# A change to a kernel

A Trainium2 kernel in raw Bass. Each change is traced through the code before it is run; then its result is given, and at the end why.

## The inputs

The reference program's inputs, by name, type and shape:

~~~text
x: float32 [4, 256, 256]
ctx_512: float32 [4, 256, 64]
L0_attn_Wq: float32 [256, 256]
L0_attn_bq: float32 [256]
L0_attn_Bq: float32 [16, 256]
L0_attn_Aq: float32 [256, 16]
L0_attn_Wk: float32 [256, 256]
L0_attn_bk: float32 [256]
L0_attn_Bk: float32 [16, 256]
L0_attn_Ak: float32 [256, 16]
L0_attn_Wv: float32 [256, 256]
L0_attn_bv: float32 [256]
L0_attn_Bv: float32 [16, 256]
L0_attn_Av: float32 [256, 16]
L0_attn_Wo: float32 [256, 256]
L0_attn_bo: float32 [256]
L0_attn_Bo: float32 [16, 256]
L0_attn_Ao: float32 [256, 16]
L0_xattn_Wq: float32 [2048, 256]
L0_xattn_w_kc_q: float32 [16, 128, 192]
L0_xattn_w_kc_kv: float32 [16, 128, 64]
L0_xattn_W_qr: float32 [16, 192, 64]
L0_xattn_W_kr: float32 [16, 64, 64]
L0_xattn_Wo: float32 [256, 2048]
L0_ffn_w_gate: float32 [1024, 256]
L0_ffn_w_up: float32 [1024, 256]
L0_ffn_w_down: float32 [256, 1024]
L0_ffn_ln_weight: float32 [1024]
L1_attn_qkv_w: float32 [768, 256]
L1_attn_qkv_b: float32 [768]
L1_attn_out_w: float32 [256, 256]
L1_attn_out_b: float32 [256]
L1_attn_alibi_slopes: float32 [16]
L1_ffn_gate_w: float32 [8, 256]
L1_ffn_w1: float32 [8, 128, 256]
L1_ffn_w2: float32 [8, 256, 128]
L1_ffn_w3: float32 [8, 128, 256]
L1_ffn_ws1: float32 [128, 256]
L1_ffn_ws2: float32 [256, 128]
L1_ffn_ws3: float32 [128, 256]
~~~

## The kernel

This version passes the check below. Parts that the changes do not touch are left out, as marked.

~~~python
from contextlib import ExitStack
import numpy as np
import concourse.bass as bass
from concourse import mybir
F32 = mybir.dt.float32
F32R = mybir.dt.float32r
BF16 = mybir.dt.bfloat16
U32 = mybir.dt.uint32
ALU = mybir.AluOpType
ACT = mybir.ActivationFunctionType
AX = mybir.AxisListType
P = 128
# ... lines 13 to 18 left out
BANK = 512
HALF = TOK // BANK
# ... lines 21 to 50 left out
def permanent_buffers(c):
    nc = c.nc
    c.ps = c.ctx.enter_context(nc.psum_tensor("ps", [P, 8, BANK], F32))
# ... lines 54 to 56 left out
    c.identb = c.sbuf("identb", [P, P], BF16)
    c.fw = c.sbuf("fw", [P, 3, DT * FFN])
    c.wb = c.sbuf("wb", [P, 3, DT * FFN], BF16)
# ... lines 60 to 70 left out
    pool.memset(c.kflat[first:first + 32, :].bitcast(F32), TWO_ONES).then_inc(cleared.sem, 1)
class FirstLoads:
    def __init__(self, c, st):
        nc = c.nc
        self.c, self.rank = c, c.io["L0_B"].shape[1]
        self.pt = st.enter_context(nc.sbuf_tensor("a0_pt", [P, 2 * QT * 4 * SEQ], F32))
        self.raw = self.pt[:, 0:2 * DT * DIM].rearrange("p (w t o) -> p w t o", w=2, t=DT)
        self.lb, self.la = (self.pt[0:self.rank, k * 4 * DIM:(k + 1) * 4 * DIM].rearrange("r (w d) -> r w d", w=4)
                            for k in (1, 2))
        self.wvo = st.enter_context(nc.sbuf_tensor("lora_wvo", [P, 2, DT, DIM], F32))
        self.x_in = [c.counter("x_in"), c.counter("x_in1")]
        self.w_in = [c.counter(f"lora_in{w}") for w in range(2)]
        self.const_in = c.counter("const_in")
        self.cast, self.prod, self.fold = c.counter("ident_cast"), c.counter("lora_prod"), c.counter("lora_fold")
    def load_weight(self, sp, w):
        sp.dma_start((self.raw if w < 2 else self.wvo)[:, w % 2, :, :],
                     self.c.io["L0_WT"][w].rearrange("(t p) o -> p t o", p=P)).then_inc(self.w_in[w // 2].sem, 16)
    def load_x(self, sp, half):
        sp.dma_start(self.c.x[:, half * TT // 2:(half + 1) * TT // 2, :],
                     self.c.io["x"][half * BANK:(half + 1) * BANK].rearrange("(t p) d -> p t d", p=P))\
            .then_inc(self.x_in[half].sem, 16)
    def sync(self, sp):
        self.load_x(sp, 0)
        self.load_weight(sp, 0)
        self.load_weight(sp, 1)
        self.load_x(sp, 1)
        self.load_weight(sp, 2)
        self.load_weight(sp, 3)
    def scalar(self, act):
        act.dma_start(self.c.ident[:, :], self.c.io["ident"]).then_inc(self.const_in.sem, 16)
        act.dma_start(self.lb, self.c.io["L0_B"].rearrange("w r d -> r w d")).then_inc(self.const_in.sem, 16)
        act.dma_start(self.la, self.c.io["L0_AT"].rearrange("w r d -> r w d")).then_inc(self.const_in.sem, 16)
    def products(self, pe, first):
        if first == 0:
            pe.wait_ge(self.const_in.sem, 48)
        for w in range(first, first + 2):
            la = self.la[:, w, :]
            if w < 2:
                la = la.rearrange("r (o h d) -> r o d h", o=2, d=16)
            for t in range(DT):
                mm = pe.matmul(self.c.ps[:, 4 + w, t * DIM:(t + 1) * DIM], self.lb[:, w, t * P:(t + 1) * P],
                               la, start=True, stop=True)
            mm.then_inc(self.prod.sem, 1)
    def cast_identity(self, dve):
        dve.wait_ge(self.const_in.sem, 48)
        dve.tensor_copy(self.c.identb[:, :], self.c.ident[:, :]).then_inc(self.cast.sem, 1)
    def folded(self, dve, w, tile):
        if w >= 2:
            dve.wait_ge(self.w_in[1].sem, 32)
# ... lines 120 to 125 stand in the diff
        stats = st.enter_context(nc.sbuf_tensor(f"{name}_stats", [P, TT, 6], F32))
        mv = st.enter_context(nc.sbuf_tensor(f"{name}_mv", [P, TT, 2], F32))
        std = st.enter_context(nc.sbuf_tensor(f"{name}_std", [P, TT], F32))
        rstd = st.enter_context(nc.sbuf_tensor(f"{name}_rstd", [P, TT], F32))
        stats_done, mv_done, var_done = c.counter("ln_stats"), c.counter("ln_mv"), c.counter("ln_var")
        std_done, rstd_done = c.counter("ln_std"), c.counter("ln_rstd")
        xn_done, tr_done, ev_done = c.counter("ln_xn"), c.counter("ln_tr"), c.counter("ln_ev")
        HT = TT // 2
        def some(half):
            return slice(half * HT, (half + 1) * HT)
        def tiles(half):
            return range(half * HT, (half + 1) * HT)
        with nc.Block() as block:
            @block.vector
            def _(dve):
                def statistics(half):
                    for t in tiles(half):
                        dve.bn_stats(stats[:, t, :], c.x[:, t, :]).then_inc(stats_done.sem, 1)
                    for t in tiles(half):
                        dve.wait_ge(stats_done.sem, stats_done.at(t + 1))
                        dve.bn_aggr(mv[:, t, :], stats[:, t, :]).then_inc(mv_done.sem, 1)
                    dve.wait_ge(mv_done.sem, mv_done.at((half + 1) * HT))
                    dve.tensor_scalar(std[:, some(half)], mv[:, some(half), 1], LN_EPS, None, ALU.add)\
                        .then_inc(var_done.sem, 1)
                def normalised(half):
                    dve.wait_ge(std_done.sem, std_done.at(half + 1))
                    dve.reciprocal(rstd[:, some(half)], std[:, some(half)]).then_inc(rstd_done.sem, 1)
                    dve.wait_ge(rstd_done.sem, rstd_done.at(half + 1))
                    for t in tiles(half):
                        dve.tensor_scalar(c.xn[:, t, :], c.x[:, t, :], mv[:, t, 0:1], rstd[:, t:t + 1],
                                          ALU.subtract, ALU.mult).then_inc(xn_done.sem, 1)
                statistics(0)
                statistics(1)
                normalised(0)
                normalised(1)
                if want_t:
                    for k in (1, 3):
                        dve.wait_ge(tr_done.sem, tr_done.at(k + 1))
                        dve.tensor_copy(c.xnT[:, k % 2, (k // 2) * BANK:(k // 2 + 1) * BANK],
                                        c.ps[:, k, :]).then_inc(ev_done.sem, 1)
            @block.scalar
            def _(act):
                for half in range(2):
                    act.wait_ge(var_done.sem, var_done.at(half + 1))
                    act.activation(std[:, some(half)], std[:, some(half)], ACT.Sqrt).then_inc(std_done.sem, 1)
                if want_t:
                    for k in (0, 2):
                        act.wait_ge(tr_done.sem, tr_done.at(k + 1))
                        act.activation(c.xnT[:, k % 2, (k // 2) * BANK:(k // 2 + 1) * BANK],
                                       c.ps[:, k, :], ACT.Copy).then_inc(ev_done.sem, 1)
            if beside is not None:
# ... lines 177 to 185 stand in the diff
                            if k % 2 == 0:
                                pe.wait_ge(xn_done.sem, xn_done.at(t + 1))
                            mm = pe.transpose(c.ps[:, k, j * P:(j + 1) * P],
                                              c.xn[:, t, (k % 2) * P:(k % 2 + 1) * P], c.ident[:, :])
                        mm.then_inc(tr_done.sem, 1)
            @block.sync
            def _(sp):
                sp.wait_ge(xn_done.sem, xn_done.at(TT))
                if want_t:
                    sp.wait_ge(ev_done.sem, ev_done.at(4))
        for s, n in ((stats_done, TT), (mv_done, TT), (var_done, 2), (std_done, 2), (rstd_done, 2),
                     (xn_done, TT), (tr_done, 4 if want_t else 0), (ev_done, 4 if want_t else 0)):
            s.done(n)
def store_part(sp, w, part, dst, parts, stored):
    for k, p in enumerate(((0, 0, 0, 1, 1, 2), (0, 1, 2, 0, 1, 0))[w]):
        if p == part:
            sp.dma_start(dst[:, k], parts[:, part, :]).then_inc(stored.sem, 16)
def attention_block(c, st, name, wqk_in, wvo, bias_io, alibi=False, first=None, scales=None, late_loads=None, last_loads=None):
    nc, io = c.nc, c.io
    HD, HEADS, GROUPS = 16, 16, 4
    N = BATCH * GROUPS
    S_ROWS = TERMS * HD + (6 if alibi else 0)
    T_ROWS = S_ROWS + 2
    UNITS = 3 if alibi else 4
    LAG, TLAG = 4, 3
    MAXR = 4 * 2
    SCALE = 0.25
    NG = 2 * DT * HALF
    HT = TT // 2
    wv, wo = wvo[:, 0], wvo[:, 1]
    ORDER = ((0, 0, 0), (0, 1, 1), (1, 1, 2), (1, 0, 0))
    with ExitStack() as tmp:
        def sb(n, shape, dt=F32):
            return tmp.enter_context(nc.sbuf_tensor(f"{name}_{n}", shape, dt))
        stats, mv = sb("stats", [P, TT, 6]), sb("mv", [P, TT, 2])
        std, rstd = sb("std", [P, TT]), sb("rstd", [P, TT])
        parts = sb("parts", [P, 2, DT, 3, TOK], BF16)
        rest = sb("rest", [P, 2, BANK])
        bcol, bv, bo = sb("bcol", [P, 2, DT]), sb("bv", [P, DT]), sb("bo", [P, DIM])
        bvb, nmr = sb("bvb", [P, DT, P]), sb("nmr", [P, HT])
        vs = sb("vs", [P, TT, HEADS, SCOLS])
        pt = (first.pt if first is not None else sb("pt", [P, 2 * QT * 4 * SEQ]))[:, :]\
            .rearrange("p (i t n) -> p i t n", i=2, t=QT)
        one8 = sb("one8", [P, 4 * QT])
        nm = sb("nm", [P, ITEMS, 4 * QT])
        nms = sb("nms", [P, ITEMS, 2, 4 * QT], BF16)
        mT = sb("mT", [MAXR, ITEMS, SEQ], BF16)
        rec, on = sb("rec", [P, TT, HEADS]), sb("on", [P, 2, HEADS, HD])
        onT = sb("onT", [P, 2, DT, P])
        maskb = c.maskb if alibi else None
# ... lines 236 to 265 left out
        def half_cols(half):
            return slice(half * BANK, (half + 1) * BANK)
# ... lines 268 to 277 left out
        with nc.Block() as block:
            @block.sync
            def _(sp):
# ... lines 281 to 312 left out
                sp.dma_start(bo[:, :], io[bias_io][3:4, :].broadcast_to([P, DIM])).then_inc(bias_in.sem, 16)
# ... lines 314 to 370 left out
            def _(dve):
# ... lines 372 to 422 left out
                def quotients(t):
# ... lines 424 to 429 left out
                    dve.tensor_tensor(on[:, t % 2, :, :], bank[:, :, 0:HD],
                                      rec[:, t, :].unsqueeze(2).broadcast_to([P, HEADS, HD]), ALU.mult)\
# ... lines 432 to 495 left out
            def _(act):
# ... lines 497 to 540 left out
                def exponentials(n, kt):
# ... lines 542 to 545 left out
                    act.activation(pt[:, n % 2, kt, 0:banks * BANK],
# ... lines 547 to 562 left out
                for dt in range(DT):
                    act.activation(bvb[:, dt, :], bv[:, dt:dt + 1].broadcast_to([P, P]), ACT.Copy).then_inc(bvb_done.sem, 1)
# ... lines 565 to 625 left out
            def _(pe):
# ... lines 627 to 686 left out
                def causal_scores(n, u, bank):
# ... lines 688 to 694 left out
                    pe.matmul(diagonal, c.identb[:, :],
# ... lines 696 to 700 left out
                def max_transpose(n):
# ... lines 702 to 708 left out
                    for qt in range(QT):
                        mm = pe.matmul(c.ps[0:MAXR, 7, qt * P:(qt + 1) * P],
                                       rows.rearrange("p (r t) -> p t r", t=QT)[:, qt, :], c.identb[:, :],
# ... lines 712 to 730 left out
                def causal_scores_t(n, kt):
                    width = SEQ if kt == 0 else P
                    for head in range(0, 4, BANK // width):
                        heads = range(head, head + BANK // width)
# ... lines 735 to 741 left out
                        mm = pe.matmul(diagonal, c.identb[:, :],
# ... lines 743 to 909 left out
def attention_stage(c, name, hd, shared_k, scale, v, scr_q, scr_k, av_all, alibi=False):
# ... lines 911 to 921 left out
    with ExitStack() as st:
# ... lines 923 to 953 left out
        with nc.Block() as block:
            @block.sync
            def _(sp):
                with sp.Fori(0, N_ITER) as it:
                    for i in range(ITEMS):
                        n = it * ITEMS + i
                        toks = bass.ds(seq_of(it, i) * SEQ, SEQ)
                        hg = i % per_seq
                        sp.wait_ge(st_done.sem, st_done.at(2 * n + 2))
                        for dst, scr, heads in ((qs, scr_q, 4), (ks, scr_k, NK)):
                            sp.dma_start(dst[0:rows, i, :, :], scr[heads * hg:heads * (hg + 1), :, :, toks]
                                         .rearrange("h k d q -> (k d) h q")).then_inc(in_q[i].sem, 16)
            @block.gpsimd
            def _(pool):
                pool.memset(vs[:, :, :, :, :], 1.0).then_inc(filled.sem, 1)
                pool.memset(one8[:, :], 1.0).then_inc(filled.sem, 1)
                pool.wait_ge(filled.sem, filled.at(2))
                with pool.Fori(0, N_ITER) as it:
                    for i in range(ITEMS):
                        n = it * ITEMS + i
                        pool.wait_ge(av_done.sem, av_done.at(n + 1))
                        pool.wait_ge(filled.sem, filled.at(1))
                        hg = i % per_seq
                        pool.tensor_copy(vs[:, i, :, :, 0:hd],
                                         v[:, bass.ds(seq_of(it, i) * QT, QT), hg * NK * hd:(hg + 1) * NK * hd]
                                         .rearrange("p t (h d) -> p t h d", h=NK)).then_inc(v_in.sem, 1)
                        pool.wait_ge(mx_done.sem, mx_done.at(UNITS * n + UNITS))
                        pool.tensor_tensor(nms[:, i, 0, :], nm[:, i, :], one8[:, :], ALU.mult)\
                            .then_inc(nh_done.sem, 1)
                        pool.wait_ge(nh_done.sem, nh_done.at(n + 1))
                        pool.tensor_tensor(nms[:, i, 1, :], nm[:, i, :], nms[:, i, 0, :],
                                           ALU.subtract).then_inc(nl_done.sem, 1)
# ... lines 986 to 1018 left out
            def _(act):
# ... lines 1020 to 1026 left out
                def exponentials(it, i, kt):
# ... lines 1028 to 1031 left out
                    act.activation(pt[:, i % 2, kt, 0:banks * BANK],
# ... lines 1033 to 1045 left out
            def _(pe):
# ... lines 1047 to 1063 left out
                def causal_scores(i, u, bank):
# ... lines 1065 to 1070 left out
                    pe.matmul(diagonal, c.identb[:, :],
                              maskb[:, 0, 0:len(heads) * P].rearrange("p (h k) -> p h k", k=P),
                              start=False, stop=True, skip_group_check=True).then_inc(s_done.sem, 1)
                def max_transpose(it, i):
# ... lines 1075 to 1078 left out
                    pe.matmul(c.ps[0:MAXR, 7, 0:P], nms[:, i, :, :].rearrange("p a b -> p (a b)"),
                              c.identb[:, :], start=True, stop=True).then_inc(tr_done.sem, 1)
# ... lines 1081 to 1100 left out
                def causal_scores_t(i, kt):
                    width = SEQ if kt == 0 else P
                    for first in range(0, 4, BANK // width):
                        heads = range(first, first + BANK // width)
# ... lines 1105 to 1110 left out
                        mm = pe.matmul(diagonal, c.identb[:, :],
# ... lines 1112 to 1162 left out
def normalise_stage(c, st, name, groups, hd, av_all, wo, bias_io, beside=None):
    nc, io = c.nc, c.io
    heads = 4 * groups
    nb = groups * P // BANK
    with ExitStack() as tmp:
# ... lines 1168 to 1181 left out
        with nc.Block() as block:
# ... lines 1183 to 1214 left out
            def _(dve):
                def residual(t):
                    dve.wait_ge(y_done.sem, y_done.at(t + 1))
                    dve.tensor_tensor(c.x[:, t, :], c.ps[:, 6 + t % 2, 0:DIM], c.x[:, t, :], ALU.add)\
                        .then_inc(x_done.sem, 1)
                if wo is not None:
                    dve.wait_ge(xb_done.sem, xb_done.at(1))
                for t in range(TT):
                    dve.wait_ge(tr_done.sem, tr_done.at(t + 1))
                    dve.reciprocal(rec[:, t, :], out_view(t)[:, :, hd:hd + 1].squeeze(2)).then_inc(rec_done.sem, 1)
                    dve.wait_ge(rec_done.sem, rec_done.at(t + 1))
                    dve.tensor_tensor(on[:, t, :, :], out_view(t)[:, :, 0:hd],
                                      rec[:, t, :].unsqueeze(2).broadcast_to([P, heads, hd]), ALU.mult)\
                        .then_inc(on_done.sem, 1)
                    if wo is None:
                        dve.wait_ge(on_done.sem, on_done.at(t + 1))
                        dve.tensor_tensor(c.x[:, t, :], on[:, t, :, :].rearrange("p h d -> p (h d)"),
                                          c.x[:, t, :], ALU.add).then_inc(x_done.sem, 1)
                    elif t >= 2:
                        residual(t - 2)
                if wo is not None:
                    residual(TT - 2)
                    residual(TT - 1)
            if wo is not None:
                @block.sync
                def _(sp):
                    sp.dma_start(bo[:, :], io[bias_io][3:4, :].broadcast_to([P, DIM])).then_inc(bias_in.sem, 16)
                    if beside is not None:
                        beside(sp)
                @block.gpsimd
                def _(pool):
                    pool.wait_ge(bias_in.sem, bias_in.at(16))
                    pool.tensor_tensor(c.x[:, :, :], c.x[:, :, :],
                                       bo[:, :].unsqueeze(1).broadcast_to([P, TT, DIM]), ALU.add)\
                        .then_inc(xb_done.sem, 1)
                @block.scalar
                def _(act):
                    for t in range(TT):
                        act.wait_ge(t2_done.sem, t2_done.at(t + 1))
                        act.activation(onT[:, :, t * P:(t + 1) * P],
                                       c.ps[:, 4 + t % 2, 0:DIM].rearrange("p (t n) -> p t n", t=DT),
                                       ACT.Copy).then_inc(onT_done.sem, 1)
# ... lines 1257 to 1265 left out
class WeightScales:
# ... lines 1267 to 1274 left out
    def part(self, j):
        return self.c.fw[:, j // 4, j % 4 * BANK:(j % 4 + 1) * BANK]
    def loads(self, sp, j):
        if j >= 4:
            sp.wait_ge(self.summed.sem, j - 3)
        sp.dma_start(self.part(j), self.c.io["f_w"][j // 4, :, j % 4 * BANK:(j % 4 + 1) * BANK])\
# ... lines 1281 to 1283 left out
    def scalar(self, act, j):
        act.wait_ge(self.w_in[j % 4].sem, self.w_in[j % 4].at(16 * (j // 4 + 1)))
        act.activation(self.c.wb[:, j // 4, j % 4 * BANK:(j % 4 + 1) * BANK], self.part(j), ACT.Abs,
# ... lines 1287 to 1328 left out
def mla_stage(c):
    nc, io = c.nc, c.io
    with ExitStack() as st:
# ... lines 1332 to 1343 left out
        qcs = sb("qcs", [P, HALF, 3, 2, BANK])
# ... lines 1345 to 1392 left out
        def half_cols(half):
            return slice(half * BANK, (half + 1) * BANK)
        def seq_cols(b):
            return slice(b * SEQ, (b + 1) * SEQ)
        with nc.Block() as block:
            @block.sync
            def _(sp):
                def copy_queries(p, half):
                    for h in range(2):
                        sp.wait_ge(q_hi.sem, 4 * p + 2 * half + h + 1)
                        sp.dma_start(q2[0:R, h, half_cols(half)].bitcast(F32),
                                     qs[rows(h), h, half_cols(half)].bitcast(F32)).then_inc(q2_in[half].sem, 16)
                sp.wait_ge(k_hi.sem, k_hi.at(1))
                sp.dma_start(kHH[CTX:P, :].bitcast(F32), kHH[0:CTX, :].bitcast(F32)).then_inc(k_copied.sem, 16)
                sp.wait_ge(k_lo.sem, k_lo.at(1))
                sp.dma_start(kLL[CTX:P, :].bitcast(F32), kLL[0:CTX, :].bitcast(F32)).then_inc(k_copied.sem, 16)
                sp.dma_start(kLt[0:CTX, :].bitcast(F32), kLL[0:CTX, :].bitcast(F32)).then_inc(k_copied.sem, 16)
                for p in range(PAIRS):
                    if p + 1 < PAIRS:
                        sp.wait_ge(turned.sem, turned.at(p + 1))
                        c.mla.load_k(sp, p + 1)
                        sp.wait_ge(folded.sem, p + 1)
                        c.mla.load_a(sp, p + 1)
                    copy_queries(p, 0)
                    if p + 1 < PAIRS:
                        sp.wait_ge(n_done.sem, p + 1)
                        c.mla.load_n(sp, p + 1)
                    copy_queries(p, 1)
            @block.gpsimd
            def _(pool):
                def by_seq(a):
                    return a.rearrange("p (b t) d -> p b (t d)", t=QT)
                def table(k):
                    return tabk[:, k, :].unsqueeze(1).broadcast_to([P, BATCH, QT * CTX])
# ... lines 1427 to 1436 left out
                for p in range(PAIRS):
                    pool.wait_ge(stt.sem, 4 * p + 2)
                    for k in range(3):
# ... lines 1440 to 1445 left out
                        pool.tensor_scalar(c.wb[:, k, p * CHUNK:(p + 1) * CHUNK], w, 1.0, None, ALU.min)\
# ... lines 1447 to 1449 left out
            def _(dve):
                def rotate(p, k):
                    half, tile = k // 3, TILE_ORDER[k % 3]
                    dve.wait_ge(qb.sem, 6 * p + k + 1)
                    for cs in range(2):
                        dve.tensor_tensor(
                            qcs[:, half, tile, cs, :].rearrange("p (b q) -> p b q", q=SEQ),
                            c.ps[:, QB_BANKS[k], :].rearrange("p (b q) -> p b q", q=SEQ),
                            tab[:, cs, tile, :].unsqueeze(1).broadcast_to([P, 2, SEQ]), ALU.mult)\
# ... lines 1459 to 1897 left out
class AlibiRows:
    STEPS = 10
    def __init__(self, c, st, hd, scale):
# ... lines 1901 to 1907 left out
        self.maskf = sb("maskf", [P, 2, BANK])
        self.step, self.loaded, self.filled = c.counter("at_alibi"), c.counter("at_alibi_in"), c.counter("at_fill_in")
    def moves(self, sp):
        c, loaded = self.c, self.loaded
        sp.dma_start(self.slope[:, 0:1], c.io["slopes"]).then_inc(loaded.sem, 16)
        sp.dma_start(self.pos[:, :], c.io["pos"].broadcast_to([16, SEQ])).then_inc(loaded.sem, 16)
# ... lines 1914 to 1924 left out
    def split(self, dve):
# ... lines 1926 to 1928 left out
        dve.tensor_copy(parts[:, 3:6, :], self.pos[:, :].unsqueeze(1).broadcast_to([16, 3, SEQ])).then_inc(step.sem, 1)
# ... lines 1930 to 1932 left out
        dve.tensor_copy(wide[:, 0, :], self.slope[:, 1:2].broadcast_to([16, SEQ])).then_inc(step.sem, 1)
# ... lines 1934 to 1942 left out
def ffn_stages(c):
    nc, io = c.nc, c.io
    with ExitStack() as st:
        wb, mean = c.wb, c.fmean
        layer_norm(c, "ln3", want_t=False)
# ... lines 1948 to 1952 left out
        xqT = sb("xqT", [P, DT, TOK], BF16)
        h = sb("h", [P, TT, FFN])
        sg = sb("sg", [P, 2, FFN])
        a_s, q_s, tr, ev = c.counter("f_a"), c.counter("f_q"), c.counter("f_tr"), c.counter("f_ev")
        gu, silu, hd = c.counter("f_gu"), c.counter("f_silu"), c.counter("f_h")
        sq = c.counter("f_sq")
        ssq = sb("ssq", [P, TT])
        junk = sb("junk", [P, FFN])
        def bank16(k):
            return c.ps[:, k, :].bitcast(BF16)
        alibi = AlibiRows(c, st, 16, 0.25)
        with nc.Block() as block:
            @block.sync
            def _(sp):
                w_in = c.counter("a1_w_in")
                for k in range(4):
                    sp.dma_start(c.a1_w[:, k, :, :], io["L1_WT"][k].rearrange("(t p) o -> p t o", p=P))\
                        .then_inc(w_in.sem, 16)
                alibi.moves(sp)
                sp.wait_ge(w_in.sem, 64)
            @block.vector
            def _(dve):
                dve.tensor_reduce(amax[:, :], c.xn[:, :, :], AX.X, ALU.max, apply_absolute_value=True)\
                    .then_inc(a_s.sem, 1)
                dve.wait_ge(a_s.sem, 1)
                dve.tensor_scalar(amax[:, :], amax[:, :], QUANT_EPS, None, ALU.max).then_inc(a_s.sem, 1)
                dve.wait_ge(a_s.sem, 2)
                dve.reciprocal(qsc[:, :], amax[:, :]).then_inc(a_s.sem, 1)
                dve.wait_ge(a_s.sem, 3)
                dve.tensor_scalar(qsc[:, :], qsc[:, :], INT8_MAX, None, ALU.mult).then_inc(a_s.sem, 1)
                for k in range(2):
                    dve.tensor_scalar(deq[:, k, :], amax[:, :], mean[:, k:k + 1], 1.0 / INT8_MAX,
                                      ALU.mult, ALU.mult).then_inc(a_s.sem, 1)
                dve.wait_ge(a_s.sem, 6)
                for t in range(TT):
                    dve.tensor_scalar(c.xn[:, t, :], c.xn[:, t, :], qsc[:, t:t + 1], INT8_MAX, ALU.mult, ALU.min)\
                        .then_inc(q_s.sem, 1)
                for g in range(HALF):
                    some = slice(g * TT // 2, (g + 1) * TT // 2)
                    dve.wait_ge(q_s.sem, 2 * g + TT)
                    dve.tensor_scalar(c.xn[:, some, :], c.xn[:, some, :], INT8_MIN, ROUND, ALU.max, ALU.add)\
                        .then_inc(q_s.sem, 1)
                    dve.wait_ge(q_s.sem, 2 * g + TT + 1)
                    dve.tensor_scalar(xq[:, some, :], c.xn[:, some, :], -ROUND, None, ALU.add).then_inc(q_s.sem, 1)
                alibi.split(dve)
                for t in range(TT):
                    dve.wait_ge(silu.sem, t + 1)
                    b = 4 * (t % 2) + 2
                    dve.scalar_tensor_tensor(h[:, t, :], c.ps[:, b:b + 2, :].rearrange("p b n -> p (b n)"),
                                             deq[:, 1, t:t + 1], sg[:, t % 2, :], ALU.mult, ALU.mult)\
# ... lines 2003 to 2008 stand in the diff
                    for dt in range(DT):
                        mm = pe.transpose(bank16(dt)[:, t * P:(t + 1) * P], xq[:, t, dt * P:(dt + 1) * P],
                                          c.identb[:, :])
                mm.then_inc(tr.sem, 1)
                pe.wait_ge(ev.sem, 2)
                for t in range(TT):
                    if t >= 2:
                        pe.wait_ge(hd.sem, t - 1)
                    for k in range(2):
                        for n in range(FFN // BANK):
                            for dt in range(DT):
                                mm = pe.matmul(c.ps[:, 4 * (t % 2) + 2 * k + n, :], xqT[:, dt, t * P:(t + 1) * P],
                                               wb[:, k, dt * FFN + n * BANK:dt * FFN + (n + 1) * BANK],
                                               start=(dt == 0), stop=(dt == DT - 1))
                    mm.then_inc(gu.sem, 1)
            @block.gpsimd
            def _(pool):
                ones_rows(c, pool, alibi.rows, c.cleared)
            def square(act, t):
                act.wait_ge(hd.sem, t + 1)
                if t:
                    act.wait_ge(sq.sem, t)
                act.activation(junk[:, :], h[:, t, :], ACT.Square, accum_out=ssq[:, t:t + 1]).then_inc(sq.sem, 1)
            @block.scalar
            def _(act):
                act.wait_ge(tr.sem, 1)
                for dt in range(DT):
                    act.activation(xqT[:, dt, :], bank16(dt), ACT.Copy).then_inc(ev.sem, 1)
                for t in range(TT):
                    act.wait_ge(gu.sem, t + 1)
                    if t >= 2:
                        act.wait_ge(hd.sem, t - 1)
                    b = 4 * (t % 2)
                    act.activation(sg[:, t % 2, :], c.ps[:, b:b + 2, :].rearrange("p b n -> p (b n)"),
                                   ACT.Silu, scale=deq[:, 0, t:t + 1]).then_inc(silu.sem, 1)
                    if t >= 1:
                        square(act, t - 1)
                square(act, TT - 1)
        c.cleared.done(1)
        with ExitStack() as tmp:
            def sb2(n, shape, dt=F32):
                return tmp.enter_context(nc.sbuf_tensor(f"f2_{n}", shape, dt))
            lnw = sb2("lnw", [P, FFN])
            rstd = sb2("rstd", [P, TT])
            am, qs2 = sb2("am", [P, TT]), sb2("qs2", [P, TT])
            dd = sb2("dd", [P, TT])
            hq = sb2("hq", [P, 2, FFN], BF16)
            hqT = sb2("hqT", [P, 2, FT, P], BF16)
            lnw_in, r_s, std_s = c.counter("f2_in"), c.counter("f2_r"), c.counter("f2_std")
            v_s, n_s, m_s, k_s = c.counter("f2_v"), c.counter("f2_n"), c.counter("f2_m"), c.counter("f2_k")
            q2, tr2, ev2, y_s, x_s = (c.counter("f2_q"), c.counter("f2_tr"), c.counter("f2_ev"),
                                      c.counter("f2_y"), c.counter("f2_x"))
            with nc.Block() as block:
                @block.sync
                def _(sp):
                    sp.dma_start(lnw[:, :], io["f_ln"].broadcast_to([P, FFN])).then_inc(lnw_in.sem, 16)
                @block.scalar
                def _(act):
                    act.wait_ge(r_s.sem, 1)
                    act.activation(rstd[:, :], rstd[:, :], ACT.Sqrt).then_inc(std_s.sem, 1)
                    def normalise(t):
                        act.activation(h[:, t, :], h[:, t, :], ACT.Copy, scale=rstd[:, t:t + 1]).then_inc(v_s.sem, 1)
                    act.wait_ge(r_s.sem, 2)
                    for t in range(3):
                        normalise(t)
                    for t in range(TT):
                        act.wait_ge(tr2.sem, t + 1)
                        if t >= 2:
                            act.wait_ge(y_s.sem, t - 1)
                        act.activation(hqT[:, t % 2, :, :].rearrange("p f n -> p (f n)"), bank16(t % 2), ACT.Copy)\
                            .then_inc(ev2.sem, 1)
                        if t + 3 < TT:
                            normalise(t + 3)
                @block.gpsimd
                def _(pool):
                    pool.wait_ge(lnw_in.sem, 16)
                    for t in range(TT):
                        pool.wait_ge(v_s.sem, t + 1)
                        pool.tensor_tensor(h[:, t, :], h[:, t, :], lnw[:, :], ALU.mult).then_inc(n_s.sem, 1)
                @block.vector
                def _(dve):
                    dve.tensor_scalar(rstd[:, :], ssq[:, :], 1.0 / FFN, RMS_EPS, ALU.mult, ALU.add)\
                        .then_inc(r_s.sem, 1)
                    dve.wait_ge(std_s.sem, 1)
                    dve.reciprocal(rstd[:, :], rstd[:, :]).then_inc(r_s.sem, 1)
                    def residual(t):
                        dve.wait_ge(y_s.sem, t + 1)
                        dve.scalar_tensor_tensor(c.x[:, t, :], c.ps[:, 2 + t % 2, 0:DIM], dd[:, t:t + 1],
                                                 c.x[:, t, :], ALU.mult, ALU.add).then_inc(x_s.sem, 1)
                    for t in range(TT):
                        one = slice(t, t + 1)
                        dve.wait_ge(n_s.sem, t + 1)
                        dve.tensor_reduce(am[:, one], h[:, t, :], AX.X, ALU.max, apply_absolute_value=True)\
                            .then_inc(m_s.sem, 1)
                        dve.wait_ge(m_s.sem, t + 1)
                        dve.tensor_scalar(am[:, one], am[:, one], QUANT_EPS, None, ALU.max).then_inc(k_s.sem, 1)
                        dve.wait_ge(k_s.sem, 4 * t + 1)
                        dve.reciprocal(qs2[:, one], am[:, one]).then_inc(k_s.sem, 1)
                        dve.tensor_scalar(dd[:, one], am[:, one], mean[:, 2:3], 1.0 / INT8_MAX, ALU.mult, ALU.mult)\
                            .then_inc(k_s.sem, 1)
                        dve.wait_ge(k_s.sem, 4 * t + 2)
                        dve.tensor_scalar(qs2[:, one], qs2[:, one], INT8_MAX, None, ALU.mult).then_inc(k_s.sem, 1)
                        dve.wait_ge(k_s.sem, 4 * t + 4)
                        if t >= 2:
                            dve.wait_ge(tr2.sem, t - 1)
                        quantise(dve, h[:, t, :], qs2[:, one], hq[:, t % 2, :], q2, 3 * t, TT)
                        if t >= 1:
                            residual(t - 1)
                    residual(TT - 1)
                    dve.wait_ge(x_s.sem, TT)
                @block.tensor
                def _(pe):
                    for t in range(TT + 1):
                        if t >= 1:
                            u = t - 1
                            pe.wait_ge(ev2.sem, u + 1)
                            if u >= 2:
                                pe.wait_ge(x_s.sem, u - 1)
                            for f in range(FT):
                                mm = pe.matmul(c.ps[:, 2 + u % 2, 0:DIM], hqT[:, u % 2, f, :],
                                               wb[:, 2, f * DIM:(f + 1) * DIM],
                                               start=(f == 0), stop=(f == FT - 1))
                            mm.then_inc(y_s.sem, 1)
                        if t < TT:
                            pe.wait_ge(q2.sem, 3 * t + 3)
                            if t >= 2:
                                pe.wait_ge(ev2.sem, t - 1)
                            for f in range(FT):
# ... lines 2137 to 2142 stand in the diff
        with ExitStack() as own:
            w = c.a1_w
            attention_block(c, own, "a1", w[:, 0:2], w[:, 2:4], "L1_bias", alibi=True, late_loads=lambda sp, n: load_experts(c, sp, n))
        layer_norm(c, "ln5")
        with ExitStack() as own:
            v = own.enter_context(nc.sbuf_tensor("x1_v", [P, TT, CTX], F32))
            split_context(c, v)
            av = own.enter_context(nc.sbuf_tensor("x1_av", [P, 8, TOK], F32))
            attention_stage(c, "x1", 8, True, 8.0 ** -0.5, v, c.scr_xq, c.scr_xk, av)
            normalise_stage(c, own, "x1n", 8, 8, av, None, None)
def split_context(c, v):
    nc, io = c.nc, c.io
    with ExitStack() as tmp:
        def sb(n, shape, dt=F32):
            return tmp.enter_context(nc.sbuf_tensor(f"xs_{n}", shape, dt))
        qp = sb("qp", [P, DT, 3, TOK], BF16)
        kp = sb("kp", [CTX, 3, TOK], BF16)
        qrest, krest = sb("qrest", [P, DT, TOK]), sb("krest", [CTX, TOK])
        v_in, tr, k_s, qh, q_r, q_m, ql, stored, cleared = (
            c.counter("xs_v"), c.counter("xs_tr"), c.counter("xs_k"), c.counter("xs_qh"), c.counter("xs_qr"),
            c.counter("xs_qm"), c.counter("xs_ql"), c.counter("xs_st"), c.counter("xs_cleared"))
        kps = c.ps[0:CTX, 0:2, :].rearrange("p b n -> p (b n)")
        with nc.Block() as block:
            @block.sync
            def _(sp):
                sp.dma_start(v[:, :, :], io["ctx"].rearrange("(t p) d -> p t d", p=P)).then_inc(v_in.sem, 16)
                for part, (q_done, k_count) in enumerate(((qh, 1), (q_m, 3), (ql, 4))):
                    for dt in range(DT):
                        sp.wait_ge(q_done.sem, dt + 1)
                        store_part(sp, 0, part, c.scr_xq[16 * dt:16 * dt + 16], qp[:, dt, :, :], stored)
                    sp.wait_ge(k_s.sem, k_count)
                    store_part(sp, 1, part, c.scr_xk, kp[:, :, :], stored)
                sp.wait_ge(stored.sem, 16 * TERMS * (DT + 1))
            @block.gpsimd
            def _(pool):
                for k, (tile, first) in enumerate(((c.qs[:, :, :, :], 0), (c.ks[:, :, 0:1, :], 0),
                                                   (c.qs[:, :, :, :], 96), (c.ks[:, :, 0:1, :], 96))):
                    rows = slice(0, 96) if first == 0 else slice(96, P - 2)
                    pool.memset(tile[rows].bitcast(F32), 0.0).then_inc(cleared.sem, 1)
                    pool.wait_ge(cleared.sem, k + 1)
            @block.tensor
            def _(pe):
                pe.wait_ge(v_in.sem, 16)
                for t in range(TT):
                    mm = pe.transpose(c.ps[0:CTX, t // 4, (t % 4) * P:(t % 4 + 1) * P], v[:, t, :],
                                      c.ident[:, :])
                mm.then_inc(tr.sem, 1)
            @block.scalar
            def _(act):
                for dt in range(DT):
                    act.activation(qp[:, dt, 0, :], c.xnT[:, dt, :], ACT.Copy).then_inc(qh.sem, 1)
                act.wait_ge(tr.sem, 1)
                act.activation(kp[:, 0, :], kps, ACT.Copy).then_inc(k_s.sem, 1)
                for dt in range(DT):
                    act.wait_ge(q_r.sem, dt + 1)
                    act.activation(qp[:, dt, 1, :], qrest[:, dt, :], ACT.Copy).then_inc(q_m.sem, 1)
                act.wait_ge(k_s.sem, 2)
                act.activation(kp[:, 1, :], krest[:, :], ACT.Copy).then_inc(k_s.sem, 1)
            @block.vector
            def _(dve):
                for dt in range(DT):
                    dve.wait_ge(qh.sem, dt + 1)
                    dve.tensor_tensor(qrest[:, dt, :], c.xnT[:, dt, :], qp[:, dt, 0, :], ALU.subtract)\
                        .then_inc(q_r.sem, 1)
                dve.wait_ge(k_s.sem, 1)
                dve.tensor_tensor(krest[:, :], kps, kp[:, 0, :], ALU.subtract).then_inc(k_s.sem, 1)
                for dt in range(DT):
                    dve.wait_ge(q_m.sem, dt + 1)
                    dve.tensor_tensor(qp[:, dt, 2, :], qrest[:, dt, :], qp[:, dt, 1, :], ALU.subtract)\
                        .then_inc(ql.sem, 1)
                dve.wait_ge(k_s.sem, 3)
                dve.tensor_tensor(kp[:, 2, :], krest[:, :], kp[:, 1, :], ALU.subtract).then_inc(k_s.sem, 1)
EW = 2 * DT * EH + DIM
def expert_weights(c, slot):
    if slot == 0:
        return c.wb[:, :, :].rearrange("p k n -> p (k n)").bitcast(F32)[:, 0:EW]
# ... lines 2219 to 2236 left out
def moe_stages(c, out):
# ... lines 2238 to 2242 left out
    with ExitStack() as st:
# ... lines 2244 to 2275 left out
        hTp = sb("hTp", [P, 2, 2, BANK], F32R)
        h1g, h3g = sb("h1g", [P, 2, BANK]), sb("h3g", [P, 2, BANK])
        sg, hT = sb("sg", [P, 2, BANK]), sb("hT", [P, 2, BANK])
# ... lines 2279 to 2283 left out
        def cols(half):
            return slice(half * BANK, (half + 1) * BANK)
        def up_bank(j, half):
            return c.ps[:, 4 + 2 * j + half, :]
        with nc.Block() as block:
            @block.sync
            def _(sp):
                sp.dma_start(gw[:, :, :], io["gate_wT"].rearrange("(t p) e -> p t e", p=P)).then_inc(g_in.sem, 16)
                sp.dma_start(iota[:, :], io["iota"].broadcast_to([P, EXPERTS])).then_inc(g_in.sem, 16)
                sp.wait_ge(gev.sem, 1)
                sp.dma_start(c.scr_g, gT[:, :]).then_inc(gst.sem, 16)
                sp.wait_ge(gst.sem, 16)
                for e in range(EXPERTS):
                    if e >= BUF:
                        sp.wait_ge(m3.sem, 2 + 2 * (e - BUF) + 2)
                        sp.wait_ge(gm.sem, 2 * (e - BUF) + 2)
                    sp.dma_start(gb[:, e % BUF], c.scr_g[e:e + 1, :].broadcast_to([P, TOK]))\
                        .then_inc(gb_in[e % BUF].sem, 16)
                dst = out.rearrange("(t p) d -> p t d", p=P)
                for k in range(TT // 2):
                    sp.wait_ge(x_s.sem, k + 1)
                    sp.dma_start(dst[:, 2 * k:2 * k + 2, :], c.x[:, 2 * k:2 * k + 2, :]).then_inc(stored.sem, 16)
                sp.wait_ge(stored.sem, stored.at(16 * (TT // 2)))
            @block.gpsimd
            def _(pool):
                for slot in range(1, NX):
                    if slot >= BUF:
                        pool.wait_ge(down.sem, 2 * (slot - BUF) + 2)
                    split_weights(pool, slot)
            @block.vector
            def _(dve):
                def router():
# ... lines 2316 to 2324 left out
                    for k in range(TOPK):
                        dve.tensor_tensor(hit[:, k, :, :], iota[:, :].unsqueeze(1).broadcast_to([P, TT, EXPERTS]),
                                          bidf[:, :, k:k + 1].broadcast_to([P, TT, EXPERTS]), ALU.is_equal)\
                            .then_inc(st_s.sem, 1)
                    for k in range(TOPK):
                        dve.wait_ge(st_s.sem, 2 + k)
                        dve.tensor_tensor(hit[:, k, :, :], hit[:, k, :, :],
                                          best[:, :, k:k + 1].broadcast_to([P, TT, EXPERTS]), ALU.mult)\
# ... lines 2333 to 2454 left out
def build_program(nc, io, out):
    with ExitStack() as ctx:
# ... lines 2457 to 2473 left out
        with ExitStack() as st:
            stack_slots(c, st, "a1")
            c.maskb = st.enter_context(nc.sbuf_tensor("a1_maskb", [P, 2, BANK], BF16))
# ... lines 2477 to 2559 left out
~~~

## The check

Each version is built for the chip and then run in the instruction-level simulator with its race detector on. The run must end, and the outputs must be finite and agree with the reference within bounds. A version can fail by a data race, a semaphore race, a deadlock, NaN or inf, wrong values, a read of memory that it has not written, or a refusal by the build. The simulator fills memory that was never written with NaN and refuses most reads of bytes that still belong to an earlier tile. The race detector takes semaphore waits and drains, with what follows from them, as order. Queue order serves between TensorE's matmuls and transposes, except in the row-tile case below; on another engine it does not order a compute instruction's write after an earlier compute instruction's read, whatever the distance. It also counts as data races, when nothing orders them, two engines on one PSUM bank and 32-partition quadrant, reads included; two matmuls from different row tiles of one tiling mode into one bank and quadrant; and two Pool instructions in which different Q7 cores both read or both write the same 16 partitions, the cores being counted from each operand's start partition. A wait on an engine's compute instruction covers its earlier compute instructions. Most reads of SBUF or PSUM bytes last written under another tensor's name are refused, padding included.

## Change 1, to the kernel above

~~~diff
--- before.py
+++ after.py
@@ -120,6 +120,10 @@
         dve.wait_ge(self.prod.sem, w + 1)
         dve.scalar_tensor_tensor(tile, self.c.ps[:, 4 + w, :].rearrange("p (t o) -> p t o", t=DT),
                                  0.5, tile, ALU.mult, ALU.add).then_inc(self.fold.sem, 1)
+def rehearse(c, pe, count):
+    for _ in range(count):
+        pe.matmul(c.ps[:, 7, :].rearrange("p (j n) -> p j n", n=P), c.identb[:, :],
+                  c.identb[:, :].unsqueeze(1).broadcast_to([P, BANK // P, P]), start=True, stop=True)
 def layer_norm(c, name, want_t=True, beside=None):
     nc = c.nc
     with ExitStack() as st:
@@ -177,9 +181,10 @@
                 @block.gpsimd
                 def _(pool):
                     beside(pool)
-            if want_t:
-                @block.tensor
-                def _(pe):
+            @block.tensor
+            def _(pe):
+                rehearse(c, pe, 20)
+                if want_t:
                     for k in range(4):
                         for j in range(4):
                             t = 4 * (k // 2) + j
@@ -2003,6 +2008,7 @@
                         .then_inc(hd.sem, 1)
             @block.tensor
             def _(pe):
+                rehearse(c, pe, 36)
                 for t in range(TT):
                     if t % (TT // 2) == 0:
                         pe.wait_ge(q_s.sem, TT + 2 + 2 * (t // (TT // 2)))
@@ -2137,6 +2143,7 @@
                                 mm = pe.transpose(bank16(t % 2)[:, f * P:(f + 1) * P],
                                                   hq[:, t % 2, f * P:(f + 1) * P], c.identb[:, :])
                             mm.then_inc(tr2.sem, 1)
+                            rehearse(c, pe, 8)
 def layer1_attentions(c):
     nc, io = c.nc, c.io
     with ExitStack() as st:
~~~

### Trace

1. The hunks, in order.
 - Hunk 1 adds `rehearse(c, pe, count)`: `count` matmuls into `c.ps[:, 7, :]`, stationary `c.identb`, moving `c.identb` repeated four times, `start=True, stop=True`, no semaphore.
 - Hunk 2 gives `layer_norm` a tensor block in every case, with 20 such matmuls first. The transposes into banks 0 to 3 stay under `want_t`.
 - Hunk 3 puts 36 of them at the head of the TensorE queue in the first `ffn_stages` block.
 - Hunk 4 puts 8 after the increment of `tr2` in each of the TT trips with `t < TT` in the second block.
 - No buffer, counter or space is added.

2. Operand shapes. `identb` is `[P, P]` BF16. The moving operand is `unsqueeze(1).broadcast_to([P, BANK // P, P])`, so `[128, 4, 128]` with a zero step in the middle dimension, 512 columns. The output is bank 7 viewed as `[128, 4, 128]` fp32, which is 2048 bytes, one whole bank starting on the bank boundary. The Trainium skill's PSUM page allows up to 512 fp32 columns in one bank per matmul. The partition dimension is dim 0 on all three operands. The repeat is on a read, and the output names each element once. Both inputs are BF16 in SBUF. The operands are legal.

3. Is `identb` written before the first rehearsal? Its only printed writer is `cast_identity`, a VectorE copy that increments `cast`, in `FirstLoads`. `FirstLoads` serves `attention_block` through `first=`, which allocates its own `stats, mv, std, rstd`, so the first normalisation is not a `layer_norm` call. The order of stages in `build_program` is left out. A `layer_norm` call in front of the first attention would need `x`, whose printed loads are also in `FirstLoads`. For `ln3` and `ln5` the later position is plain. The tensor is made once in `permanent_buffers`, so the name does not change. The lines point to a written identity, with the call order unseen.

4. `rehearse` waits on nothing, so what orders it after the previous block? A passing case shows what a block boundary gives. `layer_norm(c, "ln5")` ends with sync waiting `ev_done.at(4)`. Then `split_context` has ScalarE read `c.xnT[:, dt, :]` at once, although the `dt = 1` half was written by VectorE (`for k in (1, 3)`). Only the block boundary can order that read. Therefore anything some engine has waited for in one block is likely before TensorE in the next.

5. Which accesses to bank 7 can precede a `layer_norm`? In `normalise_stage`, `residual(t)` reads `c.ps[:, 6 + t % 2, 0:DIM]`, bank 7 at odd t, but it runs only if `wo` is given; the call for "x1n" passes None, so there the write of `c.x[:, t, :]` with `x_done` is the one under `if wo is None`, which reads no PSUM. No final wait on `x_done` is printed (lines 1257 to 1265 are left out). But a `layer_norm` after it starts with `bn_stats(stats[:, t, :], c.x[:, t, :])` and no wait, and a VectorE write followed by a VectorE read needs more than queue order. If the version before passes, that `x` write under `if wo is None` is complete at the boundary by a drain or by a wait. For `attention_block` the closing lines are left out; the max copies from bank 7 feed later score matmuls, and the final output again goes into `c.x`. The MLA ending is unseen.

6. `layer_norm` with `want_t=True`: 20 matmuls to bank 7, then k = 0: wait `xn_done` 1, 2, 3, 4, transposes into bank 0, `tr_done` 1; k = 1 into bank 1; k = 3 into bank 3, `tr_done` 4. ScalarE reads banks 0 and 2, VectorE banks 1 and 3. None reads bank 7, so there is no bank conflict. Sync waits `ev_done` 4, which follows `tr_done` 4, and a wait on a TensorE instruction covers its earlier ones. All rehearsals are complete by the exit. `beside(pool)` is on GpSimd, which cannot touch PSUM.

7. `want_t=False`, `ln3`: no increment follows the 20 matmuls. Could they still be live when `ffn_stages` starts? The first bank 7 user there is TensorE itself, with 36 more writes from the same full-array position. The skill's tensor page has MATMULs start and complete in program order, so write against write is ordered. The next readers are step 8. The skipped counters remain right: `tr_done` is declared with 0 and rehearsal raises nothing.

8. First ffn block. After 36 rehearsals, t = 0 waits `q_s` >= TT + 2 and transposes into banks 0 and 1. Then `ev` 2. Matmuls for t = 0 fill banks 0 to 3, and for t = 1 banks 4 to 7, with `start=(dt == 0)`: the first clears the bits of bank 7, so the identity values left there are overwritten, not added. VectorE reads banks 6 and 7 for t = 1 after `silu` 2, which follows `gu` 2, which covers all rehearsals. For t = 3, TensorE waits `hd` 2. The final trip t = 7 behaves alike. No other engine reads bank 7 before `gu` 2: ScalarE only reads `bank16(dt)`, banks 0 and 1, and the `alibi` split works in SBUF.

9. Second block, the riskiest place: the last VectorE read of bank 7, in `hd` for t = 7, against the first `rehearse(c, pe, 8)`. At t = 0 TensorE waits `q2` 3, transposes into bank 0, increments `tr2`, and rehearses. `q2` comes from VectorE, later on the queue than the `hd` read, and a wait on it covers the earlier ones. Also `square(act, TT - 1)` waited `hd` TT. That read is ordered.

10. Middle trip t = 3: u = 2 waits `ev2` 3 and `x_s` 1, writes bank 2, increments `y_s`; then `q2` 12, `ev2` 2, transposes into bank 1, `tr2` 4, rehearsal to bank 7. Readers in this block are `bank16(t % 2)` in banks 0 and 1 and `c.ps[:, 2 + t % 2, 0:DIM]` in banks 2 and 3. Bank 7 has no reader. `mm` is not rebound by `rehearse`, and the increment already sits on the transpose before it.

11. Last trip: t = 7 rehearses, then t = 8 waits `ev2` 8 and issues the u = 7 matmuls with `y_s` 8. VectorE waits `y_s` 8 and `x_s` TT at the end, so the last 8 rehearsals are covered before `attention_block` a1 uses bank 7 in `max_transpose`, whose matmul is a fresh write.

12. Could the clearing of bank 7 break an open group? Every rehearsal starts and stops in itself, and no group spans one: in hunk 4 the `y` groups close with `stop=(f == FT - 1)` in other banks, and in the other two places nothing is open. Nor do added matmuls wait on anything, so no cycle can arise.

13. Weighing: no printed line yields a race, a stale read or an illegal operand. The riskiest new access is the unwaited first write to bank 7 at the head of a `layer_norm`; the immediate `bn_stats` read of `c.x` implies the preceding write of `c.x` has completed at the boundary, and in "x1n", where `wo` is None, no `residual` reads bank 7. For hunk 4, `pe.wait_ge(q2.sem, 3 * t + 3)` closes it. What remains is the unseen call order and the endings of unseen stages. The forecast is a pass.

Verdict before the run: it passes the check (chance of passing: 88 in 100).

### Result

The version passed the check. It also gave the right result on a Trainium2 chip.

## Why change 1 passed

A near version produced NaN or inf:

~~~text
NonfiniteError: wb has 124 nan elements, 0.189208984375%
~~~

From that version to this one:

~~~diff
--- before.py
+++ after.py
@@ -123,5 +123,6 @@
 def rehearse(c, pe, count):
     for _ in range(count):
-        pe.matmul(c.ps[:, 7, :], c.identb[:, :], c.wb[:, 0, 0:BANK], start=True, stop=True)
+        pe.matmul(c.ps[:, 7, :].rearrange("p (j n) -> p j n", n=P), c.identb[:, :],
+                  c.identb[:, :].unsqueeze(1).broadcast_to([P, BANK // P, P]), start=True, stop=True)
 def layer_norm(c, name, want_t=True, beside=None):
     nc = c.nc
~~~

The riskiest point is what `rehearse` reads, because it waits on nothing. It reads only `c.identb`, whose one printed writer is `cast_identity`. No printed line reuses that buffer, so nothing printed makes its BF16 contents other than finite once they are written.

The near version streamed `c.wb[:, 0, 0:BANK]` instead. That slice has 128 × 512 = 65536 elements, and 124 / 65536 is exactly the message's 0.189208984375%. The message names `wb` but not the call.

The `layer_norm` of "ln5" is likely. Before it, `attention_block` for "a1" gets `late_loads` that call `load_experts`, and `expert_weights` for slot 0 returns `c.wb` with `.bitcast(F32)`. Read as BF16, the low half of each fp32 word is an arbitrary pattern, and about one in 256 has an all-ones exponent. For 32768 low halves that is about 128, close to 124. The body of `load_experts` is left out.

The rule, from the code and the message, is that to pass the check each operand of a plain dummy matmul must hold finite values of the dtype it is read as.

Bank 7 is safe in the printed blocks that rehearse: `layer_norm` and the second `ffn_stages` block have no reader of it, and in the first one `start=(dt == 0)` overwrites it before VectorE reads it. The PSUM page says `first_mm` clears the bits and overwrites.

The trace in hindsight. Step 3 decided it, by asking who writes `identb`. It did not ask whether another dtype's data later shares those bytes, which is what broke `wb`; no printed line does that to `identb`.

Step 8 is false in "ScalarE only reads `bank16(dt)`": before `gu` 2 it also reads `c.ps[:, b:b + 2, :]` at t = 0. Those are again banks 0 and 1, so the conclusion stands.

Steps 3 and 5 rest on left-out call order and stage endings. Step 9 takes the `q2` increment from the unseen `quantise`, and step 11 takes "a fresh write" from a matmul whose flags are left out. The pass settles these doubts for the checker. The chip run gave the right result.

To carry over. When dummy matmuls are added to a TensorE queue, check that their input buffer is written before every call and holds finite values of the dtype read, including after a `bitcast` reuse of the buffer, and that no other engine still uses the output bank.
